# A change to a kernel

A Trainium2 kernel in Tile for eight cores. Each change is traced through the code before it is run; then its result is given, and at the end why.

## The inputs

From the reference program:

~~~python
kernel_name = 'mk_metaformer_d1_conv_nchw2048_r4_c02cf1'
_drawn_inputs = setup_float32
def setup_float32(seed: int=0):
    np.random.seed(seed)
    _w = jnp.asarray
    def _rec_inputs():
        import jax
        import jax.numpy as jnp
        _gk = jax.random.key(0)
        x = -0.0002221 + 1 * jax.random.normal(jax.random.fold_in(_gk, 1), (16, 512, 24, 8), jnp.float32)
        return x
    x = _rec_inputs()
    def _L0_conv_setup():
        import jax, jax.numpy as jnp
        from jax import lax
        import numpy as np
        B, C, H, W = (16, 512, 24, 8)
        CR = C // 8
        key = jax.random.key(0)
        k1, k2, k3, k4 = jax.random.split(key, 4)
        x = jax.random.normal(k1, (B, C, H, W), dtype=jnp.float32)
        fc1_w = jax.random.normal(k2, (CR, C), dtype=jnp.float32) * (1.0 / np.sqrt(C))
        fc2_w = jax.random.normal(k3, (C, CR), dtype=jnp.float32) * (1.0 / np.sqrt(CR))
        sa_w = jax.random.normal(k4, (1, 2, 7, 7), dtype=jnp.float32) * 0.1
        return {'x': x, 'fc1_w': fc1_w, 'fc2_w': fc2_w, 'sa_w': sa_w}
    _L0_conv_all = _L0_conv_setup()
    _L0_conv_in = {k: v for k, v in _L0_conv_all.items() if k in ('fc1_w', 'fc2_w', 'sa_w')}
    del _L0_conv_all
    def _L0_ffn_setup():
        import jax, jax.numpy as jnp
        import numpy as np
        EPS = 1e-05
        def _bitlinear(x, w):
            rms = jax.lax.rsqrt(jnp.maximum(jnp.mean(w * w), EPS))
            w_quant = jnp.clip(jnp.round(w * rms), -1.0, 1.0) / rms
            w_quant = jax.lax.stop_gradient(w_quant - w) + w
            scale = 127.0 / jnp.maximum(jnp.max(jnp.abs(x), axis=-1, keepdims=True), EPS)
            x_quant = jnp.clip(jnp.round(x * scale), -128.0, 127.0) / scale
            x_quant = jax.lax.stop_gradient(x_quant - x) + x
            return jnp.einsum('bsd,fd->bsf', x_quant, w_quant)
        key = jax.random.key(0)
        k1, k2, k3 = jax.random.split(key, 3)
        n_embd, d_ff = (512, 2048)
        B, S = (4, 512)
        x = jax.random.normal(k1, (B, S, n_embd), dtype=jnp.float32)
        w1 = jax.random.normal(k2, (d_ff, n_embd), dtype=jnp.float32) * 0.02
        w2 = jax.random.normal(k3, (n_embd, d_ff), dtype=jnp.float32) * 0.02
        return {'x': x, 'w1': w1, 'w2': w2}
    _L0_ffn_all = _L0_ffn_setup()
    _L0_ffn_in = {k: v for k, v in _L0_ffn_all.items() if k in ('w1', 'w2')}
    del _L0_ffn_all
    return {'x': x, 'L0_conv_fc1_w': _L0_conv_in['fc1_w'], 'L0_conv_fc2_w': _L0_conv_in['fc2_w'], 'L0_conv_sa_w': _L0_conv_in['sa_w'], 'L0_ffn_w1': _L0_ffn_in['w1'], 'L0_ffn_w2': _L0_ffn_in['w2']}
def setup_float32(seed=0):
    import zlib
    import numpy as np
    out = dict(_drawn_inputs(seed))
    spreads = {}
    factors = {}
    for name, (base, spread) in spreads.items():
        noise = np.random.default_rng([zlib.crc32(name.encode()), seed]).standard_normal(out[name].shape)
        drawn = base * np.exp(spread * noise) if base else spread * noise
        out[name] = jnp.asarray(drawn.astype(out[name].dtype))
    for name, factor in factors.items():
        out[name] = (out[name] * factor).astype(out[name].dtype)
    return out
def setup_inputs():
    return {k: jnp.asarray(v).astype(jnp.bfloat16) for k, v in setup_float32(0).items()}
~~~

## The kernel

This version passes the check below.

~~~python
import concourse.bass as bass
from concourse import mybir
from concourse.libnrt import (
    PhysicalAddress,
    get_dma_mask_from_physical,
    logical_to_physical_core_id,
)
from concourse.masks import make_identity
F32 = mybir.dt.float32
BF = mybir.dt.bfloat16
FP16 = mybir.dt.float16
ALU = mybir.AluOpType
ACT = mybir.ActivationFunctionType
AX = mybir.AxisListType
MAGIC = 1536.0
MESH = ("core_a", "core_b", "hbm")
PIECES = {0: [(0, 0, 128), (1, 0, 64)], 1: [(1, 64, 128), (2, 0, 128)]}
def input_shard_spec():
    return {
        "x": (MESH, None, None, None),
        "L0_ffn_w1": (MESH, None),
        "L0_ffn_w2": (None, MESH),
    }
def kernel(tc, ins, outs):
    nc = tc.nc
    x, fc1, fc2, saw = ins["x"], ins["L0_conv_fc1_w"], ins["L0_conv_fc2_w"], ins["L0_conv_sa_w"]
    w1, w2 = ins["L0_ffn_w1"], ins["L0_ffn_w2"]
    out = outs[0]
    V, S, T, G, SY = nc.vector, nc.scalar, nc.tensor, nc.gpsimd, nc.sync
    ET = mybir.EngineType
    with (
        tc.sbuf_pool(name="const", bufs=1) as cp,
        tc.tile_pool(name="dram", bufs=1, space=bass.MemoryType.DRAM) as dp,
        tc.psum_pool(name="ps", bufs=1) as pp,
    ):
        def psA(shape, dt, name):
            return pp.tile(shape, dt, tag="A", bufs=4, name=name)
        def psT(shape, dt, name):
            return pp.tile(shape, dt, tag="T", bufs=2, name=name)
        def psM(shape, dt, name):
            return pp.tile(shape, dt, tag="M", bufs=2, name=name)
        def sb(shape, dt, name):
            return cp.tile(shape, dt, name=name, tag=name, bufs=1)
        sumall = [sb([1, 8, 2], F32, f"sumall{k}") for k in range(2)]
        w1all = [sb([128, 8, 4, 128], BF, f"w1all{i}") for i in range(2)]
        w2all = sb([128, 8, 2, 512], BF, "w2all")
        gath = [sb([128, 8, 384], BF, f"gath{k}") for k in range(4)]
        xs = sb([128, 2, 4, 192], BF, "xs")
        xv = x.rearrange("b (p j) h w -> p b j (h w)", j=4)
        w1r = sb([128, 2, 512], BF, "w1r")
        w2r = sb([128, 4, 256], BF, "w2r")
        fc1r = sb([64, 512], BF, "fc1r")
        fc2r = sb([128, 4, 64], BF, "fc2r")
        pad = sb([94, 15], BF, "pad")
        SY.dma_start(out=xs[:, 0], in_=xv[:, 0])
        SY.dma_start(out=xs[:, 1], in_=xv[:, 1])
        SY.dma_start(out=w1r[:], in_=w1.rearrange("(i p) c -> p i c", i=2))
        SY.dma_start(out=fc1r[:], in_=fc1[:, :])
        SY.dma_start(out=fc2r[:], in_=fc2.rearrange("(p j) r -> p j r", j=4))
        cc_cm = tc.collective(
            replica_groups=[list(range(8))],
            shared_outs=[*[t[:] for t in sumall], *[t[:] for t in w1all], w2all[:], *[g[:] for g in gath]], sems=9)
        cc = cc_cm.__enter__()
        ms_cm = tc.manual_schedule(engines={ET.PE, ET.DVE, ET.Activation, ET.Pool})
        ms_cm.__enter__()
        V.memset(pad[:], 0.0)
        for ch in range(2):
            (S if ch else SY).dma_start(out=pad[ch * 47 + 20:ch * 47 + 27, 4:11], in_=saw[0, ch])
        warm = sb([128, 1], F32, "warm")
        V.memset(warm[:], 0.0)
        S.activation(warm[:], warm[:], ACT.Gelu)
        idb = sb([128, 128], BF, "idb")
        make_identity(nc, idb[:])
        ones = sb([128, 128], F32, "ones")
        V.memset(ones[:], 1.0)
        nhalf = sb([128, 1], F32, "nhalf")
        V.memset(nhalf[:], -0.5)
        phalf = sb([128, 1], F32, "phalf")
        V.memset(phalf[:], 0.5)
        idh = sb([128, 128], FP16, "idh")
        make_identity(nc, idh[:])
        rev = sb([96, 96], BF, "rev")
        G.memset(rev[:], 0.0)
        G.affine_select(out=rev[:], in_=rev[:], compare_op=ALU.not_equal, fill=1.0,
                        base=-95, pattern=[[1, 96]], channel_multiplier=1)
        sel = sb([128, 3, 2], BF, "sel")
        V.memset(sel[:], 0.0)
        V.memset(sel[:, 0, 0:1], 1.0)
        V.memset(sel[0:64, 1, 0:1], 1.0)
        V.memset(sel[64:128, 1, 1:2], 1.0)
        V.memset(sel[:, 2, 1:2], 1.0)
        NP = 47 * 15
        pd = dp.tile([94, 15], BF, name="pd")
        S.dma_start(out=pd[:], in_=pad[:])
        S.dma_start(out=w2r[:], in_=w2.rearrange("(p j) f -> p j f", j=4))
        traw = []
        for hf in range(2):
            t = sb([96, 2, 360], BF, f"thalf{hf}")
            for ch in range(2):
                src = pd[0:1, 0:1]
                src = bass.AP(tensor=src.tensor, offset=src.offset + ch * NP + hf * 12 * 15,
                              ap=[[15, 12], [1, 8], [1, 353]])
                SY.dma_start(out=t[:, ch, 0:353], in_=src)
            traw.append(t)
        xt = [sb([128, 512], BF, f"xt{c}") for c in range(3)]
        xn = [sb([128, 512], BF, f"xn{c}") for c in range(3)]
        px, stt, mv, rs1 = {}, {}, {}, {}
        pT = [pp.tile([128, 2, 384], BF, tag="A", bufs=4, name=f"xnT{h}") for h in range(2)]
        def x_transposes(c, psl, v):
            if c not in px:
                px[c] = psT([128, 512], BF, "xp")
            for j in range(4):
                T.transpose(px[c][psl, j * 128:(j + 1) * 128], v[:, j, :], idb[:])
        def ln1_bn(c):
            st = stt[c] = sb([128, 6], F32, f"st{c}")
            V.bn_stats(st[:], px[c][:])
            S.copy(xt[c][:], px[c][:])
        def ln1_stats(c):
            st = stt[c]
            m = mv[c] = sb([128, 2], F32, f"mv{c}")
            V.bn_aggr(m[:], st[:])
            V.tensor_scalar(out=m[:, 1:2], in0=m[:, 1:2], scalar1=1e-6, scalar2=None, op0=ALU.add)
            rs1[c] = sb([128, 1], F32, f"rs{c}")
            G.tensor_tensor(out=rs1[c][:], in0=m[:, 1:2], in1=nhalf[:], op=ALU.pow)
        def ln1_apply(c):
            V.tensor_scalar(out=xn[c][:], in0=xt[c][:], scalar1=mv[c][:, 0:1], scalar2=rs1[c][:],
                            op0=ALU.subtract, op1=ALU.mult)
        def ln1_transposes(c):
            for j in range(4):
                T.transpose(pT[j // 2][:, j % 2, c * 128:(c + 1) * 128], xn[c][:, j * 128:(j + 1) * 128], idb[:])
        ssum = sb([128, 2], F32, "ssum")
        mysum = sb([1, 2, 2], F32, "mysum")
        grams = {}
        def gram(blocks, k):
            pm = grams[k] = psM([128, 128], F32, "pm_gram")
            for n, blk in enumerate(blocks):
                T.matmul(pm[:], lhsT=blk, rhs=blk, start=(n == 0), stop=(n == len(blocks) - 1))
        def trace(k):
            junk = sb([128, 128], F32, f"gjunk{k}")
            V.tensor_tensor_reduce(out=junk[:], in0=grams[k][:], in1=idb[:], scale=1.0, scalar=0.0,
                                   op0=ALU.mult, op1=ALU.add, accum_out=ssum[:, k:k + 1])
        def send_sum(k):
            pm = psM([1, 2], F32, "pm_sum")
            for n in range(2):
                T.matmul(pm[:, n:n + 1], lhsT=ones[:, 0:1], rhs=ssum[:, k:k + 1], start=True, stop=True)
            return pm
        def send_sum2(k, pm):
            V.tensor_copy(mysum[:, k, :], pm[:])
            inc = cc.remote_dma_broadcast_einops(sumall[k][:], mysum[:, k, :], remote_sem=cc.sems[k],
                                                 repeat="R p f -> S p R f")
            cc.wait_inc(cc.sems[k], inc, acquire=[sumall[k][:]])
        th = [sb([128, 1], F32, f"th{k}") for k in range(2)]
        def threshold(k):
            pm = psM([128, 16], F32, "pm_bc")
            T.matmul(pm[:], lhsT=ones[0:1, :], rhs=sumall[k][:].rearrange("o r k -> o (r k)"), start=True, stop=True)
            return pm
        def threshold2(k, pm):
            gg = sb([128, 1], F32, f"gg{k}")
            V.tensor_reduce(gg[:], pm[:], axis=AX.X, op=ALU.add)
            V.tensor_scalar(out=gg[:], in0=gg[:], scalar1=0.125 / (2048 * 512), scalar2=0.25e-5, op0=ALU.mult, op1=ALU.max)
            G.tensor_tensor(out=th[k][:], in0=gg[:], in1=phalf[:], op=ALU.pow)
        def ternary(k, wt, allt, sem, name):
            sh = [128, 4, wt.shape[-1]] if k == 0 else list(wt.shape)
            pos = sb(sh, BF, f"wpos{name}")
            neg = sb(sh, BF, f"wneg{name}")
            q = sb(sh, BF, f"wq{name}")
            V.tensor_scalar(out=pos[:], in0=wt, scalar1=th[k][:], scalar2=None, op0=ALU.is_gt)
            V.tensor_scalar(out=neg[:], in0=wt, scalar1=-1.0, scalar2=th[k][:], op0=ALU.mult, op1=ALU.is_gt)
            V.tensor_tensor(out=q[:], in0=pos[:], in1=neg[:], op=ALU.subtract)
            fl = allt[:].rearrange("p r a b -> p r (a b)")
            inc = cc.remote_dma_broadcast_einops(fl, q[:].rearrange("p a b -> p (a b)"),
                                                 remote_sem=sem, repeat="R p f -> S p R f")
            cc.wait_inc(sem, inc, acquire=[allt[:]])
        thalf = []
        def conv_compact():
            for hf in range(2):
                tcmp = sb([96, 2, 24, 8], BF, f"tcmp{hf}")
                G.tensor_copy(tcmp[:], traw[hf][:].rearrange("p c (h w) -> p c h w", w=15)[:, :, :, 0:8])
                thalf.append(tcmp[:].rearrange("p c h w -> p c (h w)"))
        tz = {}
        TZ = {"A": (0, 0, 0, 128, 0), "B": (0, 0, 128, 64, 0), "C": (1, 64, 0, 64, 64), "D": (1, 0, 64, 128, 64)}
        for name in "ABCD":
            tz[name] = sb([128, 2, 256], BF, f"tz{name}")
            V.memset(tz[name][:, :, 192 * (1 - TZ[name][0]):192 * (1 - TZ[name][0]) + 64], 0.0)
        def toeplitz(name):
            b, prow, t0, nt, c0 = TZ[name]
            pt = psT([128, 2, 192], BF, "tzp")
            for ch in range(2):
                for hf in range(2):
                    T.matmul(
                        pt[prow:prow + nt, ch, 96 * (1 - hf):96 * (1 - hf) + 96],
                        lhsT=thalf[hf][:, ch, t0:t0 + nt], rhs=rev[:], is_transpose=True)
            S.copy(tz[name][prow:prow + nt, :, c0:c0 + 192], pt[prow:prow + nt, :, :])
        x1 = [sb([128, 512], BF, f"x1_{c}") for c in range(3)]
        xsum = [sb([128, 1], F32, f"xsum{c}") for c in range(3)]
        yy = [sb([128, 512], BF, f"yy_{c}") for c in range(3)]
        xnT = sb([128, 4, 384], BF, "xnT")
        pool = [sb([128, 4, 2], BF, f"pool{b}") for b in range(2)]
        hs = [sb([64, 1], BF, f"hs{b}") for b in range(2)]
        tca = [sb([128, 512], BF, f"tca{b}") for b in range(2)]
        cak2 = [sb([128, 4], BF, f"cak2{b}") for b in range(2)]
        ssb = [sb([128, 2, 2], BF, f"ssb{b}") for b in range(2)]
        tg = [sb([128, 2], F32, f"tg{b}") for b in range(2)]
        pca = {}
        def at_avg(b):
            pv = psM([128, 4], F32, "pm_avg")
            cs = [c for c, _, _ in PIECES[b]]
            for j in range(4):
                for n, c in enumerate(cs):
                    T.matmul(pv[:, j:j + 1], lhsT=xn[c][:, j * 128:(j + 1) * 128], rhs=sel[:, c, b:b + 1],
                             start=(n == 0), stop=(n == len(cs) - 1))
            S.mul(pool[b][:, :, 0], pv[:], 1.0 / 192.0)
        def at_xnT(b):
            bs = slice(b * 192, (b + 1) * 192)
            for h in range(2):
                S.copy(xnT[:, 2 * h:2 * h + 2, bs], pT[h][:, :, bs])
        fold = sb([128, 4, 168], BF, "fold")
        def at_max_fold(b, step):
            o = b * 192
            if step == 0:
                V.tensor_tensor(out=fold[:, :, 0:96], in0=xnT[:, :, o:o + 96], in1=xnT[:, :, o + 96:o + 192], op=ALU.max)
            elif step == 1:
                V.tensor_tensor(out=fold[:, :, 96:144], in0=fold[:, :, 0:48], in1=fold[:, :, 48:96], op=ALU.max)
            elif step == 2:
                V.tensor_tensor(out=fold[:, :, 144:168], in0=fold[:, :, 96:120], in1=fold[:, :, 120:144], op=ALU.max)
            else:
                V.tensor_reduce(pool[b][:, :, 1], fold[:, :, 144:168], axis=AX.X, op=ALU.max)
        def at_max(b, h):
            bs = slice(b * 192, (b + 1) * 192)
            V.tensor_reduce(pool[b][:, 2 * h:2 * h + 2, 1], pT[h][:, :, bs], axis=AX.X, op=ALU.max)
        def at_fc1(b):
            ph = psM([64, 2], F32, "pm_h")
            for j in range(4):
                T.matmul(ph[:], lhsT=fc1T[:, j, :], rhs=pool[b][:, j, :], start=(j == 0), stop=(j == 3))
            return ph
        def at_relu(b, ph):
            hr = sb([64, 2], F32, f"hr{b}")
            V.tensor_scalar(out=hr[:], in0=ph[:], scalar1=0.0, scalar2=0.0, op0=ALU.max, op1=ALU.add, accum_out=hs[b][:])
        def at_fc2(b):
            pc = pca[b] = psA([128, 512], F32, "pca")
            T.matmul(pc[:], lhsT=hs[b][:].to_broadcast([64, 128]), rhs=fc2T[:], start=True, stop=True)
            pk = psM([128, 4], F32, "pm_col")
            for j in range(4):
                T.matmul(pk[:, j:j + 1], lhsT=fc2T[:, j * 128:(j + 1) * 128], rhs=hs[b][:], start=True, stop=True)
            S.activation(tca[b][:], pc[:], ACT.Tanh, scale=0.5)
            cak = sb([128, 4], F32, f"cak{b}")
            S.activation(cak[:], pk[:], ACT.Tanh, scale=0.5)
            return cak
        def at_gain(b, cak):
            V.tensor_scalar(out=tca[b][:], in0=tca[b][:], scalar1=1.0, scalar2=None, op0=ALU.add)
            V.tensor_scalar(out=cak2[b][:], in0=cak[:], scalar1=0.5 / 512, scalar2=0.5 / 512, op0=ALU.mult, op1=ALU.add)
        def at_mean(b):
            psv = psM([128, 2], F32, "pm_sv")
            if b == 0:
                cols = [(0, 0, 128), (1, 128, 192)]
            else:
                cols = [(0, 128, 256), (1, 256, 384)]
            for n, k0, k1_ in cols:
                for j in range(4):
                    T.matmul(psv[0:k1_ - k0, n:n + 1], lhsT=xnT[:, j, k0:k1_], rhs=cak2[b][:, j:j + 1], start=(j == 0), stop=(j == 3))
            for n, k0, k1_ in cols:
                S.copy(ssb[b][0:k1_ - k0, 0, n:n + 1], psv[0:k1_ - k0, n:n + 1])
        def at_y(b):
            for n, (c, p0, p1) in enumerate(PIECES[b]):
                V.tensor_tensor_reduce(out=yy[c][p0:p1, :], in0=tca[b][p0:p1, :], in1=xn[c][p0:p1, :], scale=0.5,
                                       scalar=-3.0e38, op0=ALU.mult, op1=ALU.max,
                                       accum_out=ssb[b][p0:p1, 1, n:n + 1])
        def at_conv(b):
            pg = psM([128, 2], F32, "pm_g")
            for n in range(2):
                k = 0
                for ch in range(2):
                    for pn, (tn, (c, p0, p1)) in enumerate(zip("AB" if b == 0 else "CD", PIECES[b])):
                        T.matmul(pg[:, n:n + 1], lhsT=tz[tn][p0:p1, ch, n * 128:(n + 1) * 128],
                                 rhs=ssb[b][p0:p1, ch, pn:pn + 1], start=(k == 0), stop=(k == 3))
                        k += 1
            S.activation(tg[b][:], pg[:], ACT.Tanh, scale=0.5)
        def at_gate(b):
            V.tensor_scalar(out=tg[b][:], in0=tg[b][:], scalar1=0.5, scalar2=0.5, op0=ALU.mult, op1=ALU.add)
        def at_out(b, n):
            c, p0, p1 = PIECES[b][n]
            V.scalar_tensor_tensor(out=x1[c][p0:p1, :], in0=yy[c][p0:p1, :], scalar=tg[b][p0:p1, n:n + 1],
                                   in1=xt[c][p0:p1, :], op0=ALU.mult, op1=ALU.add, accum_out=xsum[c][p0:p1, :])
        w1v = [w[:].rearrange("p r j f -> p j r f") for w in w1all]
        q1T = [sb([128, 4, 128], BF, f"q1T{c}") for c in range(3)]
        q2T = [sb([128, 16, 128], BF, f"q2T{c}") for c in range(3)]
        k1 = [sb([128, 1], F32, f"k1{c}") for c in range(3)]
        hm = [sb([128, 8], F32, f"hm{c}") for c in range(3)]
        hh = [sb([128, 2048], BF, f"h{c}") for c in range(3)]
        def norm2(c, fill=lambda n: None):
            xc = sb([128, 512], BF, f"xc{c}")
            V.tensor_scalar(out=xc[:], in0=x1[c][:], scalar1=512.0, scalar2=xsum[c][:], op0=ALU.mult, op1=ALU.subtract)
            fill(0)
            sqc = sb([128, 512], BF, f"sqc{c}")
            vs = sb([128, 2], F32, f"vs{c}")
            S.activation(sqc[:], xc[:], ACT.Square, scale=1.0 / 512.0, accum_out=vs[:, 0:1])
            am = sb([128, 4], F32, f"am{c}")
            V.tensor_reduce(am[:, 0:1], xc[:], axis=AX.X, op=ALU.max, apply_absolute_value=True)
            fill(1)
            V.tensor_scalar(out=am[:, 1:2], in0=am[:, 0:1], scalar1=512.0 * 1e-5 * (1e-5 ** 0.5), scalar2=1.0 / 127.0,
                            op0=ALU.max, op1=ALU.mult)
            fill(2)
            V.reciprocal(am[:, 2:3], am[:, 1:2])
            q1 = sb([128, 512], FP16, f"q1{c}")
            V.tensor_scalar(out=q1[:], in0=xc[:], scalar1=am[:, 2:3], scalar2=MAGIC, op0=ALU.mult, op1=ALU.add)
            V.tensor_scalar(out=vs[:, 1:2], in0=vs[:, 0:1], scalar1=1.0 / 512.0, scalar2=1e-5, op0=ALU.mult, op1=ALU.add)
            rs = sb([128, 1], F32, f"rs2{c}")
            G.tensor_tensor(out=rs[:], in0=vs[:, 1:2], in1=nhalf[:], op=ALU.pow)
            return q1, am, rs
        def fc_transposes():
            pt = psT([128, 768], BF, "fcp")
            p1 = pt[:, 0:256].rearrange("p (j r) -> p j r", j=4)
            for j in range(4):
                T.transpose(p1[:, j, :], fc1r[:, j:512:4], idb[0:64, 0:64])
            for j in range(4):
                T.transpose(pt[0:64, 256 + j * 128:256 + (j + 1) * 128], fc2r[:, j, :], idb[:])
            S.copy(fc1T[:], p1)
            S.copy(fc2T[:], pt[0:64, 256:768])
        fc1T = sb([128, 4, 64], BF, "fc1T")
        fc2T = sb([64, 512], BF, "fc2T")
        w1t = sb([128, 4, 256], BF, "w1t")
        w2t = sb([128, 2, 512], BF, "w2t")
        def w1_transposes():
            pt = psT([128, 4, 256], BF, "w1p")
            for j in range(4):
                for i in range(2):
                    T.transpose(pt[:, j, i * 128:(i + 1) * 128], w1r[:, i, j:512:4], idb[:])
            S.copy(w1t[:], pt[:])
        def w2_transposes():
            pt = psT([128, 2, 512], BF, "w2p")
            for j in range(4):
                for i in range(2):
                    T.transpose(pt[:, i, j * 128:(j + 1) * 128], w2r[:, j, i * 128:(i + 1) * 128], idb[:])
            S.copy(w2t[:], pt[:])
        def q1_transposes(c, q1):
            pq = psT([128, 4, 128], FP16, "q1p")
            for j in range(4):
                T.transpose(pq[:, j, :], q1[:, j * 128:(j + 1) * 128], idh[:])
            S.activation(q1T[c][:], pq[:], ACT.Copy, bias=-MAGIC)
        def k1_scale(c, am, rs):
            V.tensor_scalar(out=am[:, 3:4], in0=am[:, 1:2], scalar1=rs[:], scalar2=2.0 / 512.0, op0=ALU.mult, op1=ALU.mult)
            V.tensor_scalar(out=k1[c][:], in0=am[:, 3:4], scalar1=th[0][:], scalar2=None, op0=ALU.mult)
        def mm1_group(c, n):
            pa = psA([128, 512], F32, "pa")
            for j in range(4):
                T.matmul(pa[:], lhsT=q1T[c][:, j, :], rhs=w1v[n // 2][:, j, 4 * (n % 2):4 * (n % 2) + 4, :], start=(j == 0), stop=(j == 3))
            S.activation(hh[c][:, n * 512:(n + 1) * 512], pa[:], ACT.Gelu, scale=k1[c][:])
        def hmax(c, n):
            V.tensor_reduce(hm[c][:, n:n + 1], hh[c][:, n * 512:(n + 1) * 512], axis=AX.X, op=ALU.max, apply_absolute_value=True)
            if n == 3:
                V.tensor_reduce(hm[c][:, 4:5], hm[c][:, 0:4], axis=AX.X, op=ALU.max)
        q2 = [sb([128, 2048], FP16, f"q2{c}") for c in range(3)]
        def quant2(c):
            m = hm[c]
            V.tensor_scalar(out=m[:, 5:6], in0=m[:, 4:5], scalar1=1e-5, scalar2=1.0 / 127.0, op0=ALU.max, op1=ALU.mult)
            V.reciprocal(m[:, 6:7], m[:, 5:6])
            for hf in range(2):
                hs_ = slice(hf * 1024, (hf + 1) * 1024)
                V.tensor_scalar(out=q2[c][:, hs_], in0=hh[c][:, hs_], scalar1=m[:, 6:7], scalar2=MAGIC, op0=ALU.mult, op1=ALU.add)
            V.tensor_scalar(out=m[:, 7:8], in0=m[:, 5:6], scalar1=th[1][:], scalar2=2.0, op0=ALU.mult, op1=ALU.mult)
        def q2_transposes(c, hf, eng):
            pq = psT([128, 8, 128], FP16, "q2p")
            for k in range(8):
                T.transpose(pq[:, k, :], q2[c][:, (hf * 8 + k) * 128:(hf * 8 + k + 1) * 128], idh[:])
            dst = q2T[c][:, hf * 8:hf * 8 + 8, :]
            if eng is S:
                S.activation(dst, pq[:], ACT.Copy, bias=-MAGIC)
            else:
                V.tensor_scalar(out=dst, in0=pq[:], scalar1=-MAGIC, scalar2=None, op0=ALU.add)
        oT = {(b, hf): sb([128, 2, 192], BF, f"oT{b}{hf}") for b in range(2) for hf in range(2)}
        oo = [sb([128, 512], BF, f"o{c}") for c in range(3)]
        ov = out.rearrange("(r b) (p j) h w -> b p r (j h w)", b=2, j=4)
        def send(b, hf):
            k = 2 * b + hf
            sem = cc.sems[5 + k]
            src = oT[b, hf][:].rearrange("p j t -> p (j t)")
            dst = ov[b][:, :, hf * 384:(hf + 1) * 384]
            for arm in tc.SwitchCoreId([ET.Pool, ET.SP], n=256):
                node = arm.node_id_4
                rank = arm.logical % 8
                home = arm.logical - rank
                phys = [logical_to_physical_core_id(home + r, node, trn_type="TRN2") for r in range(8)]
                masks = [get_dma_mask_from_physical(p, phys[0]) for p in phys]
                if rank == 0:
                    cc.wait_entry_barrier(synchronizes=[gath[k][:]])
                    total = sum(bin(m).count("1") for m in masks[1:])
                    SY.dma_start(out=dst[:, 0, :], in_=src)
                    cc.wait_inc(sem, total, acquire=[gath[k][:]])
                    SY.dma_start(out=dst[:, 1:8, :], in_=gath[k][:, 1:8, :])
                else:
                    pa = PhysicalAddress.from_phys(phys[0], node_id=node)
                    cc.remote_dma(gath[k][:, rank, :], src, remote_sem=sem, pid=pa.pnc, routing_id=pa.rid,
                                  dma_engine_mask=masks[rank])
        def mm2(c, cs_, mid=None):
            po = psA([128, cs_.stop - cs_.start], F32, "po")
            for k in range(16):
                n, rr = k // 4, k % 4
                T.matmul(po[:], lhsT=q2T[c][:, k, :], rhs=w2all[:, 4 * (n % 2) + rr, n // 2, cs_], start=(k == 0), stop=(k == 15))
                if mid and k in mid:
                    mid[k]()
            V.scalar_tensor_tensor(out=oo[c][:, cs_], in0=po[:], scalar=hm[c][:, 7:8], in1=x1[c][:, cs_], op0=ALU.mult, op1=ALU.add)
        def out_half(c, hf):
            pq = psT([128, 2, 128], BF, "op")
            for j in range(2):
                jj = 2 * hf + j
                T.transpose(pq[:, j, :], oo[c][:, jj * 128:(jj + 1) * 128], idb[:])
            if c == 0:
                S.copy(oT[0, hf][:, :, 0:128], pq[:])
            elif c == 1:
                S.copy(oT[0, hf][:, :, 128:192], pq[:, :, 0:64])
                S.copy(oT[1, hf][:, :, 0:64], pq[:, :, 64:128])
            else:
                S.copy(oT[1, hf][:, :, 64:192], pq[:])
        H0, H1, FULL = slice(0, 256), slice(256, 512), slice(0, 512)
        x_transposes(0, slice(0, 128), xs[:, 0, :, 0:128])
        x_transposes(1, slice(0, 64), xs[:, 0, :, 128:192])
        ln1_bn(0)
        ln1_stats(0)
        x_transposes(1, slice(64, 128), xs[:, 1, :, 0:64])
        ln1_bn(1)
        ln1_stats(1)
        gram([w1r[:, i, j * 128:(j + 1) * 128] for i in range(2) for j in range(4)], 0)
        ln1_apply(0)
        trace(0)
        fc_transposes()
        ln1_apply(1)
        ln1_transposes(0)
        pm = send_sum(0)
        send_sum2(0, pm)
        ln1_transposes(1)
        at_max(0, 0)
        at_max(0, 1)
        at_avg(0)
        at_xnT(0)
        w1_transposes()
        ph = at_fc1(0)
        at_relu(0, ph)
        pm = threshold(0)
        cak = at_fc2(0)
        threshold2(0, pm)
        conv_compact()
        x_transposes(2, slice(0, 128), xs[:, 1, :, 64:192])
        ln1_bn(2)
        ln1_stats(2)
        toeplitz("A")
        toeplitz("B")
        ternary(0, w1t[:, :, 0:128], w1all[0], cc.sems[2], "1a")
        at_gain(0, cak)
        at_mean(0)
        at_y(0)
        ternary(0, w1t[:, :, 128:256], w1all[1], cc.sems[3], "1b")
        at_conv(0)
        ln1_apply(2)
        ln1_transposes(2)
        at_avg(1)
        at_gate(0)
        at_out(0, 0)
        at_xnT(1)
        toeplitz("C")
        toeplitz("D")
        gram([w2r[:, j, i * 128:(i + 1) * 128] for i in range(2) for j in range(4)], 1)
        n2 = norm2(0)
        w2_transposes()
        q1_transposes(0, n2[0])
        for n in range(4):
            at_max_fold(1, n)
        ph = at_fc1(1)
        trace(1)
        at_out(0, 1)
        at_relu(1, ph)
        cak = at_fc2(1)
        k1_scale(0, n2[1], n2[2])
        mm1_group(0, 0)
        at_gain(1, cak)
        at_mean(1)
        at_y(1)
        pm = send_sum(1)
        send_sum2(1, pm)
        mm1_group(0, 1)
        at_conv(1)
        hmax(0, 0)
        mm1_group(0, 2)
        at_gate(1)
        at_out(1, 0)
        n2 = norm2(1)
        mm1_group(0, 3)
        pm = threshold(1)
        q1_transposes(1, n2[0])
        threshold2(1, pm)
        at_out(1, 1)
        k1_scale(1, n2[1], n2[2])
        n2 = norm2(2)
        mm1_group(1, 0)
        ternary(1, w2t[:], w2all, cc.sems[4], "2")
        mm1_group(1, 1)
        hmax(0, 1)
        q1_transposes(2, n2[0])
        k1_scale(2, n2[1], n2[2])
        mm1_group(1, 2)
        hmax(0, 2)
        hmax(0, 3)
        quant2(0)
        mm1_group(1, 3)
        hmax(1, 0)
        hmax(1, 1)
        mm1_group(2, 0)
        hmax(1, 2)
        q2_transposes(0, 0, S)
        mm1_group(2, 1)
        hmax(1, 3)
        quant2(1)
        mm1_group(2, 2)
        hmax(2, 0)
        q2_transposes(0, 1, S)
        mm1_group(2, 3)
        hmax(2, 1)
        hmax(2, 2)
        hmax(2, 3)
        q2_transposes(1, 0, S)
        quant2(2)
        mm2(0, FULL, {5: lambda: q2_transposes(1, 1, S), 12: lambda: q2_transposes(2, 0, S)})
        mm2(1, H0, {4: lambda: out_half(0, 0), 10: lambda: q2_transposes(2, 1, S)})
        mm2(1, H1, {4: lambda: out_half(0, 1), 9: lambda: (out_half(1, 0), send(0, 0))})
        mm2(2, H0, {6: lambda: (out_half(1, 1), send(0, 1))})
        mm2(2, H1, {6: lambda: (out_half(2, 0), send(1, 0))})
        out_half(2, 1)
        send(1, 1)
        ms_cm.__exit__(None, None, None)
        cc_cm.__exit__(None, None, None)
~~~

## The check

Each version is built for the chip and then run in the instruction-level simulator with its race detector on. The run must end, and the outputs must be finite and agree with the reference within bounds. A version can fail by a data race, a semaphore race, a deadlock, NaN or inf, wrong values, a read of memory that it has not written, or a refusal by the build. The simulator fills memory that was never written with NaN and refuses most reads of bytes that still belong to an earlier tile. Tile gives a tile its slot at its first write; tiles of one tag take their slots in the order in which the code first writes them, while other ready work may be reordered; a deadlock over slots is found when the kernel is built.

## Change 1, to the kernel above

~~~diff
--- before.py
+++ after.py
@@ -52,6 +52,9 @@
         fc1r = sb([64, 512], BF, "fc1r")
         fc2r = sb([128, 4, 64], BF, "fc2r")
         pad = sb([94, 15], BF, "pad")
+        V.memset(pad[:], 0.0)
+        for ch in range(2):
+            (SY if ch else S).dma_start(out=pad[ch * 47 + 20:ch * 47 + 27, 4:11], in_=saw[0, ch])
         SY.dma_start(out=xs[:, 0], in_=xv[:, 0])
         SY.dma_start(out=xs[:, 1], in_=xv[:, 1])
         SY.dma_start(out=w1r[:], in_=w1.rearrange("(i p) c -> p i c", i=2))
@@ -63,9 +66,6 @@
         cc = cc_cm.__enter__()
         ms_cm = tc.manual_schedule(engines={ET.PE, ET.DVE, ET.Activation, ET.Pool})
         ms_cm.__enter__()
-        V.memset(pad[:], 0.0)
-        for ch in range(2):
-            (S if ch else SY).dma_start(out=pad[ch * 47 + 20:ch * 47 + 27, 4:11], in_=saw[0, ch])
         warm = sb([128, 1], F32, "warm")
         V.memset(warm[:], 0.0)
         S.activation(warm[:], warm[:], ACT.Gelu)
@@ -108,17 +108,19 @@
         pT = [pp.tile([128, 2, 384], BF, tag="A", bufs=4, name=f"xnT{h}") for h in range(2)]
         def x_transposes(c, psl, v):
             if c not in px:
-                px[c] = psT([128, 512], BF, "xp")
+                px[c] = (psA if c == 2 else psT)([128, 512], BF, "xp")
             for j in range(4):
                 T.transpose(px[c][psl, j * 128:(j + 1) * 128], v[:, j, :], idb[:])
         def ln1_bn(c):
             st = stt[c] = sb([128, 6], F32, f"st{c}")
             V.bn_stats(st[:], px[c][:])
             S.copy(xt[c][:], px[c][:])
-        def ln1_stats(c):
+        def ln1_stats(c, mid=None):
             st = stt[c]
             m = mv[c] = sb([128, 2], F32, f"mv{c}")
             V.bn_aggr(m[:], st[:])
+            if mid:
+                mid()
             V.tensor_scalar(out=m[:, 1:2], in0=m[:, 1:2], scalar1=1e-6, scalar2=None, op0=ALU.add)
             rs1[c] = sb([128, 1], F32, f"rs{c}")
             G.tensor_tensor(out=rs1[c][:], in0=m[:, 1:2], in1=nhalf[:], op=ALU.pow)
@@ -265,18 +267,17 @@
                 V.tensor_tensor_reduce(out=yy[c][p0:p1, :], in0=tca[b][p0:p1, :], in1=xn[c][p0:p1, :], scale=0.5,
                                        scalar=-3.0e38, op0=ALU.mult, op1=ALU.max,
                                        accum_out=ssb[b][p0:p1, 1, n:n + 1])
-        def at_conv(b):
-            pg = psM([128, 2], F32, "pm_g")
-            for n in range(2):
-                k = 0
-                for ch in range(2):
-                    for pn, (tn, (c, p0, p1)) in enumerate(zip("AB" if b == 0 else "CD", PIECES[b])):
-                        T.matmul(pg[:, n:n + 1], lhsT=tz[tn][p0:p1, ch, n * 128:(n + 1) * 128],
-                                 rhs=ssb[b][p0:p1, ch, pn:pn + 1], start=(k == 0), stop=(k == 3))
-                        k += 1
-            S.activation(tg[b][:], pg[:], ACT.Tanh, scale=0.5)
-        def at_gate(b):
-            V.tensor_scalar(out=tg[b][:], in0=tg[b][:], scalar1=0.5, scalar2=0.5, op0=ALU.mult, op1=ALU.add)
+        def at_conv(b, n):
+            pg = psM([128, 1], F32, "pm_g")
+            k = 0
+            for ch in range(2):
+                for pn, (tn, (c, p0, p1)) in enumerate(zip("AB" if b == 0 else "CD", PIECES[b])):
+                    T.matmul(pg[:], lhsT=tz[tn][p0:p1, ch, n * 128:(n + 1) * 128],
+                             rhs=ssb[b][p0:p1, ch, pn:pn + 1], start=(k == 0), stop=(k == 3))
+                    k += 1
+            S.activation(tg[b][:, n:n + 1], pg[:], ACT.Tanh, scale=0.5)
+        def at_gate(b, n):
+            V.tensor_scalar(out=tg[b][:, n:n + 1], in0=tg[b][:, n:n + 1], scalar1=0.5, scalar2=0.5, op0=ALU.mult, op1=ALU.add)
         def at_out(b, n):
             c, p0, p1 = PIECES[b][n]
             V.scalar_tensor_tensor(out=x1[c][p0:p1, :], in0=yy[c][p0:p1, :], scalar=tg[b][p0:p1, n:n + 1],
@@ -417,75 +418,76 @@
         ln1_bn(0)
         ln1_stats(0)
         x_transposes(1, slice(64, 128), xs[:, 1, :, 0:64])
+        x_transposes(2, slice(0, 128), xs[:, 1, :, 64:192])
         ln1_bn(1)
         ln1_stats(1)
         gram([w1r[:, i, j * 128:(j + 1) * 128] for i in range(2) for j in range(4)], 0)
         ln1_apply(0)
         trace(0)
-        fc_transposes()
+        w1_transposes()
         ln1_apply(1)
         ln1_transposes(0)
         pm = send_sum(0)
         send_sum2(0, pm)
         ln1_transposes(1)
+        ln1_bn(2)
         at_max(0, 0)
-        at_max(0, 1)
+        ln1_stats(2, lambda: at_max(0, 1))
         at_avg(0)
+        fc_transposes()
         at_xnT(0)
-        w1_transposes()
         ph = at_fc1(0)
         at_relu(0, ph)
+        ln1_apply(2)
         pm = threshold(0)
         cak = at_fc2(0)
         threshold2(0, pm)
         conv_compact()
-        x_transposes(2, slice(0, 128), xs[:, 1, :, 64:192])
-        ln1_bn(2)
-        ln1_stats(2)
+        ln1_transposes(2)
         toeplitz("A")
         toeplitz("B")
+        at_avg(1)
+        at_xnT(1)
         ternary(0, w1t[:, :, 0:128], w1all[0], cc.sems[2], "1a")
         at_gain(0, cak)
         at_mean(0)
         at_y(0)
-        ternary(0, w1t[:, :, 128:256], w1all[1], cc.sems[3], "1b")
-        at_conv(0)
-        ln1_apply(2)
-        ln1_transposes(2)
-        at_avg(1)
-        at_gate(0)
+        at_max(1, 0)
+        at_max(1, 1)
+        at_conv(0, 0)
+        at_gate(0, 0)
+        at_conv(0, 1)
         at_out(0, 0)
-        at_xnT(1)
         toeplitz("C")
         toeplitz("D")
-        gram([w2r[:, j, i * 128:(i + 1) * 128] for i in range(2) for j in range(4)], 1)
-        n2 = norm2(0)
-        w2_transposes()
+        ph = at_fc1(1)
+        n2 = norm2(0, lambda n: at_relu(1, ph) if n == 1 else None)
+        cak = at_fc2(1)
         q1_transposes(0, n2[0])
-        for n in range(4):
-            at_max_fold(1, n)
-        ph = at_fc1(1)
-        trace(1)
-        at_out(0, 1)
-        at_relu(1, ph)
-        cak = at_fc2(1)
+        ternary(0, w1t[:, :, 128:256], w1all[1], cc.sems[3], "1b")
         k1_scale(0, n2[1], n2[2])
+        at_gain(1, cak)
         mm1_group(0, 0)
-        at_gain(1, cak)
         at_mean(1)
         at_y(1)
+        at_gate(0, 1)
+        at_out(0, 1)
+        at_conv(1, 0)
+        at_conv(1, 1)
+        gram([w2r[:, j, i * 128:(i + 1) * 128] for i in range(2) for j in range(4)], 1)
+        mm1_group(0, 1)
+        at_gate(1, 0)
+        at_out(1, 0)
+        trace(1)
+        n2 = norm2(1)
         pm = send_sum(1)
         send_sum2(1, pm)
-        mm1_group(0, 1)
-        at_conv(1)
-        hmax(0, 0)
         mm1_group(0, 2)
-        at_gate(1)
-        at_out(1, 0)
-        n2 = norm2(1)
+        w2_transposes()
         mm1_group(0, 3)
+        q1_transposes(1, n2[0])
+        at_gate(1, 1)
         pm = threshold(1)
-        q1_transposes(1, n2[0])
         threshold2(1, pm)
         at_out(1, 1)
         k1_scale(1, n2[1], n2[2])
@@ -493,6 +495,7 @@
         mm1_group(1, 0)
         ternary(1, w2t[:], w2all, cc.sems[4], "2")
         mm1_group(1, 1)
+        hmax(0, 0)
         hmax(0, 1)
         q1_transposes(2, n2[0])
         k1_scale(2, n2[1], n2[2])
~~~

### Trace

1. Hunks in order.
 - Hunks 1 and 2: `V.memset(pad[:], 0.0)` and the two `saw` loads move ahead of the x loads, the collective and the manual schedule; the queues for ch 0 and 1 swap (`SY if ch else S`).
 - Hunk 3: `px[2]` moves from tag T to tag A; `ln1_stats` gains `mid`.
 - Hunk 4: `at_conv` and `at_gate` take `n`; `pg` becomes [128,1], one tile of tag M per n.
 - Hunk 5: the main sequence is reordered. Batch 1 uses `at_max` instead of `at_max_fold`; `at_relu(1, ph)` goes into `norm2(0)` as a fill; ternary "1b", gram 1, trace 1 and `w2_transposes` move later.
 - Hunk 6: `hmax(0, 0)` moves to just before `hmax(0, 1)`.

2. `pad`. The memset writes all 94x15; the loads write rows 20:27 and 67:74, columns 4:11. The rows are disjoint, and each load overlaps the memset, so Tile orders it behind. The reader remains `S.dma_start(out=pd[:], in_=pad[:])`, later in the code. Does leaving the manual region lose an ordering? The dependency is on bytes of `pad`, and both loads are plain copies on SP and ACT, which the Trainium skill on DMA lists as HWDGE issuers. V, S, `saw` and `pad` are bound by then. Closed.

3. Tag A, four slots. First writes in code order: px2, pT0, pT1, pca0, pca1, pa(0,0), pa(0,1), pa(0,2). Although `pT` is created earlier, its first write is `ln1_transposes(0)`, after `x_transposes(2, ...)`. Does pca1 wait for something behind it?
 - pca1 takes px2's slot, whose readers are `V.bn_stats` and `S.copy(xt[c][:], px[c][:])` in `ln1_bn(2)`, far ahead of `at_fc2(1)`.
 - pa(0,0) takes pca0, read by the tanh in `at_fc2(0)`.
 - pa(0,1) takes pT0: its last readers are `at_xnT(1)` on ACT and `at_max(1, 0)` on DVE, both before `at_fc1(1)`. pa(0,2) takes pT1, last read by `at_xnT(1)` and `at_max(1, 1)`.
 px2 is 1,024 bytes and pT 1,536, each inside one bank, so the banks stay 4+2+2. No cycle.

4. Tag T, two slots. Order: px0, px1, w1p, fcp, tzA, tzB, tzC, tzD, q1p0, w2p, q1p1, q1p2. w1p needs `ln1_bn(0)` done, fcp needs `ln1_bn(1)`; both stand earlier on DVE and ACT. tzA needs `S.copy(w1t...)`, tzB needs the fc1T/fc2T copies, which precede on ACT. q1p0 needs the tzC copy, w2p the tzD copy, q1p1 the ACT read of q1p0. Each release stands before the new tile in code.

5. Tag M, two slots. Order: gram0, sum0, avg0, h0, bc0, col0, avg1, sv0, g00, g01, h1, col1, sv1, g10, g11, gram1, sum1, bc1. Each tile waits for the one two places back:
 - avg0 waits for trace(0); h0 for `send_sum2(0)`; bc0 for avg0's `S.mul`; col0 for `at_relu(0)`.
 - avg1 waits for the reduce of bc0 in `threshold2(0)`, ahead on DVE; sv0 for the tanh of col0.
 - g00 waits for avg1's `S.mul`, g01 for the sv0 copies, h1 and col1 for the tanhs of g00 and g01.
 - sv1 waits for h1's reader, the `at_relu(1, ph)` inside `norm2(0)`; that is before `at_mean(1)` in code.
 - g10 waits for the col1 tanh, g11 for sv1's copies, gram1 and sum1 for the tanhs of g10 and g11, bc1 for trace(1).
 All releases are earlier.

6. The fill in `norm2(0)`: could DVE at `at_relu` wait on PE while PE waits on DVE? PE reaches `at_fc1(1)` after conv(0,1) and toeplitz C and D. Its operands are pool[1], written by `at_avg(1)` and `at_max(1, 0..1)`, all before. `at_fc2(1)` follows `at_relu`. On ACT the Square waits only for `xc`, which needs x1[0] from `at_out(0, 0)`; the tanh of `at_fc2(1)` comes after the Square. The lambda runs at once with the current `ph`. Closed.

7. Gates. `at_out(0, 1)` reads `tg[0][0:64, 1:2]`: conv(0,1) writes it, `at_gate(0, 1)` rewrites it just before. `at_out(1, 0)` reads column 0 at rows 64:128 after `at_gate(1, 0)`; `at_out(1, 1)` follows `at_gate(1, 1)`. Is any gate doubled or missing? Four convs, four gates, four outs: one each. In conv(0, n), k runs 0..3: (ch0,A),(ch0,B),(ch1,A),(ch1,B), start at 0, stop at 3; `pg` gets all 128 rows. Only one group is open in a tile.

8. x1 completeness. `norm2(0)` needs rows 0:128 of x1[0], given by `at_out(0, 0)`. `norm2(1)` needs `at_out(0, 1)` for rows 0:64 and `at_out(1, 0)` for 64:128; both stand before. `norm2(2)` follows `at_out(1, 1)`. xsum follows the same split.

9. `at_max(1, h)` reads `pT[h][:, :, 192:384]`. Columns 192:256 come from transposes of c=1, 256:384 from `ln1_transposes(2)`, earlier. It writes pool[1][:, 0:2, 1] and [:, 2:4, 1]: all four j, the same maximum as the fold. The Trainium skill on PSUM warns that two engines in one bank and quadrant collide, reads included: here ACT's `at_xnT(1)` and DVE's `at_max(1, ·)` share the bank, as do PE's transposes. Tile serializes same-bank accesses of two engines within a tensor. Closed. `fold` is left without any access, so it has no first write and nothing reads it.

10. Moved reads. `at_xnT(0)` precedes `at_mean(0)`; `at_xnT(1)` precedes `at_mean(1)`. `w1_transposes` precedes both ternary calls; `w2_transposes` precedes ternary "2"; fc1T and fc2T are written by `fc_transposes` before `at_fc1(0)`. `ln1_apply(2)` follows all of `ln1_stats(2)`, whose `mid` touches only pT[1] and pool[0]. `cak` and `n2` are consumed before each rebinding: `k1_scale(0, n2[1], n2[2])` before `norm2(1)`, `k1_scale(1, ...)` before `norm2(2)`.

11. Collectives. Semaphores are met in the order 0, 2, 3, 1, 4, then 5 to 8, identical on all cores. `mm1_group(0, 0)` and `(0, 1)` use w1all[0]; `(0, 2)` is the first to need w1all[1], and ternary "1b" stands before it. No semaphore is shared by two sends. Could the send of sum 1 sit behind a wait that needs it? `threshold(1)` comes after `send_sum2(1, pm)`. Closed. `hmax(0, 0)` still precedes the `n == 3` reduction.

12. Weighing. No slot cycle, missing writer or unordered read was found. The riskiest new access is px[2] taking an A slot before pT, making pca1 wait for a release; px[2]'s readers in `ln1_bn(2)`, far ahead of `at_fc2(1)`, close it. What remains is the unused `fold` and how the builder treats the early `pad` loads. The forecast is a pass.

Verdict before the run: it passes the check (chance of passing: 88 in 100).

### Result

The version passed the check.

## Why change 1 passed

A near version read memory that it had not written, or went out of bounds:

~~~text
concourse.bass_interp.WorkerFailure: Worker process crashed during simulation: 2 (exit code 1), 5 (exit code 1), 6 (exit code 1), 7 (exit code 1), 8 (exit code 1)
Worker 2 raised RuntimeError: Attempt to read data for sbuf tensor k10_218 (id: 73) accessed memory that's uninitialized
(The other workers' errors are in this exception's `raised`, and on stderr.)
~~~

From that version to this one:

~~~diff
--- before.py
+++ after.py
@@ -466,9 +466,9 @@
         q1_transposes(0, n2[0])
         ternary(0, w1t[:, :, 128:256], w1all[1], cc.sems[3], "1b")
+        k1_scale(0, n2[1], n2[2])
         at_gain(1, cak)
         mm1_group(0, 0)
         at_mean(1)
         at_y(1)
-        k1_scale(0, n2[1], n2[2])
         at_gate(0, 1)
         at_out(0, 1)
@@ -496,4 +496,5 @@
         ternary(1, w2t[:], w2all, cc.sems[4], "2")
         mm1_group(1, 1)
+        hmax(0, 0)
         hmax(0, 1)
         q1_transposes(2, n2[0])
~~~

The easiest place to break was the first feed-forward group. `mm1_group(0, 0)` ends in `S.activation(hh[c][:, n * 512:(n + 1) * 512], pa[:], ACT.Gelu, scale=k1[c][:])`, and `k1[0]` has one writer, `k1_scale(0, n2[1], n2[2])`. The rule comes from the code and the message: Tile orders a read after the writes that the code places before it, so a write placed later cannot feed it.

The near version called `k1_scale(0, ...)` after `mm1_group(0, 0)`, `at_mean(1)` and `at_y(1)`. The message reports a read of uninitialized `k10_218`. `k1` tiles are named `f"k1{c}"`, so this is `k1` of chunk 0, and its scale read in `mm1_group(0, 0)` is the reader that comes before the writer. This version puts the call straight after ternary "1b", ahead of the group; its inputs `n2` and `th[0]` are already written there.

The near version also lacked `hmax(0, 0)`. Column 0 of `hm[0]` would then be unwritten when `hmax(0, 3)` reduces `hm[c][:, 0:4]`. That is likely a second fault of the same kind; the message does not reach it, so its effect is not run. Here `hmax(0, 0)` stands before `hmax(0, 1)`.

On a chip. No chip run of this version is shown, and a pass in the simulator leaves that open.

The trace in hindsight. The forecast was right. Steps 3 to 5 decide the slots, and their recounted orders for tags A, T and M hold. Step 11 closes one of the near version's two gaps: `hmax(0, 0)` before the `n == 3` reduction. The other gap was not closed in words: step 10 sets `k1_scale(0, n2[1], n2[2])` only against the rebinding in `norm2(1)`, not against the scale read in `mm1_group(0, 0)`. So step 12 named the A slot of `px[2]` as riskiest, while the run that failed turned on `k1[0]`. The pass settles the doubt about the unused `fold` and the early `pad` loads for the build and simulator.

To carry over. When a change reorders calls of helper functions in a Tile kernel, list for each tile read inside a helper, the `scale=` operand of an activation included, the call that writes it, and check that this call stands earlier. Check too that every column of a later reduction still has its writer.
